# A change to a kernel

A Trainium2 kernel in raw Bass. Each change is traced through the code before it is run; then its result is given, and at the end why.

## The inputs

From the reference program:

~~~python
kernel_name = 'mk_early_fusion_embed_d1_tok_img1024_r4_a88a71'
~~~

The reference program's inputs, by name, type and shape:

~~~text
x: float32 [8, 64, 256, 4]
x_txt: int32 [8, 128]
L0_tok_Wq_w: float32 [64, 64]
L0_tok_Wq_b: float32 [64]
L0_tok_Wk_w: float32 [64, 64]
L0_tok_Wk_b: float32 [64]
L0_tok_Wv_w: float32 [64, 64]
L0_tok_Wv_b: float32 [64]
L0_tok_w_bias: float32 [256, 256]
L0_tok_out_w: float32 [256, 256]
L0_tok_out_b: float32 [256]
L0_tok_ln_g: float32 [256]
L0_tok_ln_b: float32 [256]
L0_tok_local_mask: bool [256, 256]
L0_txt_W_E: float32 [50257, 256]
L0_attn_Wq: float32 [256, 256]
L0_attn_bq: float32 [256]
L0_attn_Wk: float32 [256, 256]
L0_attn_bk: float32 [256]
L0_attn_Wv: float32 [256, 256]
L0_attn_bv: float32 [256]
L0_attn_Wo: float32 [256, 256]
L0_attn_bo: float32 [256]
L0_attn_emb_rel_k: float32 [1, 9, 16]
L0_attn_emb_rel_v: float32 [1, 9, 16]
L0_ffn_Wg: float32 [8, 256, 256]
L0_ffn_Wu: float32 [8, 256, 256]
L0_ffn_Wd: float32 [8, 256, 256]
L0_ffn_Wr: float32 [256, 8]
L0_ffn_temperature: float32 [1]
~~~

## The kernel

This version passes the check below. Parts that the changes do not touch are left out, as marked.

~~~python
from contextlib import ExitStack
import numpy as np
import concourse.bass as bass
from concourse import mybir
F32 = mybir.dt.float32
F32R = mybir.dt.float32r
BF16 = mybir.dt.bfloat16
I32 = mybir.dt.int32
U8 = mybir.dt.uint8
ALU = mybir.AluOpType
ACT = mybir.ActivationFunctionType
AX = mybir.AxisListType.X
P = 128
NB = 8
F, L, H = 64, 256, 4
E = H * F
KT = E // P
TXT = 128
T = L + TXT
TT = T // P
IT = L // P
AH, AD = 16, 16
WIN = 4
NJ = 2 * WIN + 1
NE = 8
# ... lines 26 to 28 left out
KST = SLOTS * AD
Q_PART = [0, 0, 1, 0, 2, 1]
K_PART = [0, 1, 0, 2, 0, 1]
BL = 32
WD_ = BL + 2 * WIN
ROW = WD_ * AH
BT = 64
WB = BT + 2 * WIN
ROWB = WB * AH
RJ = NJ * AH
# ... lines 39 to 43 left out
GRP = 4
PTS = 6
VC = AD + 1
EPS = 1e-5
ITEMS = AH * TT // 2
WINS = P // BL
# ... lines 50 to 61 stand in the diff
CENTER = float(np.float32(1.0 / np.e))
class Signal:
    def __init__(self, sem, n, unit=1, first=0):
        self.sem, self.n, self.unit, self.first = sem, n, unit, first
    def at(self, b, k):
        return b * (self.n * self.unit) + k * self.unit + self.first
def fusion_block(nc, a, out):
# ... lines 69 to 75 left out
    def sig(name, n, unit=1, first=0):
        return Signal(sem(name), n, unit, first)
    with ctx:
# ... lines 79 to 82 left out
        earlier = sb("earlier", [P, NE, NE])
# ... lines 84 to 87 left out
        out_w = sb("out_w", [P, KT, E])
        ln_g = sb("ln_g", [P, E])
        ln_b = sb("ln_b", [P, E])
        bv_all = sb("bv_all", [P, E])
        bo_all = sb("bo_all", [P, E])
        bq4 = sb("bq4", [P, KT])
        bk1 = sb("bk1", [P, KT])
        w_q = sb("w_q", [P, KT, E])
        w_k = sb("w_k", [P, KT, E])
        w_v = sb("w_v", [P, KT, E])
        w_o = sb("w_o", [P, KT, E])
        rel_k = sb("rel_k", [P, KT, NJ, AH])
        rel_v0 = sb("rel_v0", [P, AH, AD])
        rel_v1 = sb("rel_v1", [RJ - P, AH, AD])
        wg_hi = sb("wg_hi", [P, NE, KT, FI], F32R)
        wg_lo = sb("wg_lo", [P, NE, KT, FI], F32R)
        wu_hi = sb("wu_hi", [P, NE, KT, FI], F32R)
        wu_lo = sb("wu_lo", [P, NE, KT, FI], F32R)
        w_d = sb("w_d", [P, NE, FT, E])
        w_r = sb("w_r", [P, KT, NE])
        wr_hi = sb("wr_hi", [P, KT, NE], F32R)
        wr_lo = sb("wr_lo", [P, KT, NE], F32R)
# ... lines 110 to 112 left out
        txt_row = sb("txt_row", [P, E])
        hid = sb("hid", [P, TT, E])
# ... lines 115 to 121 left out
        o_sb = sb("o_sb", [P, AH // GRP, T])
        res = sb("res", [P, TT, E])
        x2_hi = sb("x2_hi", [P, KT, T], F32R)
        x2_lo = sb("x2_lo", [P, KT, T], F32R)
        wgt = sb("wgt", [P, TT, NE])
# ... lines 127 to 137 left out
        Z = sb("scratch", [P, ZF])
        def zone(start, *dims, rows=P):
            n = int(np.prod(dims))
            v = Z[0:rows, start:start + n]
            names = "abcd"[:len(dims)]
            if len(dims) > 1:
                v = v.rearrange(f"p ({' '.join(names)}) -> p {' '.join(names)}",
                                **{c: d for c, d in zip(names[1:], dims[1:])})
            return v
        p_t = zone(0, PTS, TT, TP)[:, :, :, PAD:PAD + T]
        ek, ekv = zone(0, IT, E), zone(512, IT, E)
        eq, dd, y_t = zone(1024, KT, L), zone(1536, KT, L), zone(2048, KT, L)
        xn = zone(4928, TT, E)
        xn_t = zone(5696, KT, T)
        qf, kf = zone(2304, KT, T), zone(3072, KT, T)
        rest = zone(4928, KT, T)
        rel_log = zone(3840, TT, RJ)
        parts = [Z[:, at:at + KT * T // 2].bitcast(BF16).rearrange("p (m t) -> p m t", m=KT)
# ... lines 156 to 163 stand in the diff
        rpair = zone(6720, TT, NE, NE)
        rpair2 = zone(6920, TT, NE, NE)
        emb_k_rows = zone(7640, NJ)
        emb_v_rows0, emb_v_rows1 = zone(7656, AD), zone(7672, AD)
        staged_w = [zone(n * NE // 2 * KT * FI, NE // 2, KT, FI) for n in range(2)]
        rel_log_b = Z[:, 4272:4272 + TT * RJ // 2].bitcast(BF16).rearrange("p (i r) -> p i r", i=TT)
        BAND_AT = ZF - TT * ROWB // 2
        band_t = Z[:, BAND_AT:ZF].bitcast(BF16).rearrange("p (i w h) -> p i w h", i=TT, h=AH)
# ... lines 172 to 177 stand in the diff
        d_band_s = nc.dram_tensor("d_band_s", [BAND], F32, kind="Internal").ap()
        d_band_w = nc.dram_tensor("d_band_w", [BAND], F32, kind="Internal").ap()
        def dram(t, offset, *dims):
            return bass.AP(tensor=t.tensor, offset=offset, ap=[list(d) for d in dims])
        loaded = [sem(f"loaded{g}") for g in range(3)]
# ... lines 183 to 214 left out
        win_done = sig("win_done", WINS * AH // 2)
        pv_done = sig("pv_done", AH // GRP)
        o_copied = sig("o_copied", AH // GRP)
        win_out = sig("win_out", 4, 16)
        relw_in = sig("relw_in", 3, 16)
# ... lines 220 to 227 stand in the diff
        res_ready = sig("res_ready", TT)
        ln3 = sig("ln3", 3 * TT)
        x2_pe, x2_hi_done, x2_lo_done = sig("x2_pe", 2), sig("x2_hi_done", 2), sig("x2_lo_done", 2)
        r_pe = sig("r_pe", 1)
        r_act = sig("r_act", 3)
        R_STEPS = 24
        r_dve = sig("r_dve", R_STEPS)
        gate_pe, up_pe = sig("gate_pe", NE * FT), sig("up_pe", NE * FT)
        silu_done = sig("silu_done", NE * FT)
        h_done = sig("h_done", NE * FT)
        down_pe = sig("down_pe", 2 * NE)
        acc_done = sig("acc_done", NE * TT, first=1)
        stored = sig("stored", 1, 16, first=16)
        units = [("gate", 0), ("up", 0), ("gate", 1), ("up", 1)]
        for e in range(NE):
            if e + 1 < NE:
                units += [("gate", 2 * e + 2), ("up", 2 * e + 2)]
            units += [("down", e, 0), ("down", e, 1)]
            if e + 1 < NE:
                units += [("gate", 2 * e + 3), ("up", 2 * e + 3)]
        after = {"up": "hidden", "down": "accumulate"}
# ... lines 249 to 251 left out
        def schedule(attention, ffn):
            left = list(units) if ffn else []
            steps = []
            late, owed = [], []
            seen = {"up": 0, "down": 0}
            def flush():
                while late:
                    steps.append(late.pop(0))
            def fill(n):
                for _ in range(min(n, len(left))):
# ... lines 262 to 268 stand in the diff
                        seen[unit[0]] += 1
# ... lines 270 to 276 stand in the diff
            for name, n in FILL_MIX:
                if name not in LATE_STEPS or ffn:
                    steps.append((name,))
                fill(n)
                if name == "mix_out" and not ffn:
                    steps.append(("prepare",))
            if not ffn:
                steps.append(("weights",))
            for n in range(ITEMS):
                steps.append(("maxima", n))
                fill(FILL_MAXIMA[n])
# ... lines 288 to 299 stand in the diff
                steps.append(("attend", n, dict(seen)))
                g, at = divmod(n - 7, 6)
                if g >= 0 and at < TT:
                    steps.append(("values", g, at, dict(seen)))
                if n >= 9 and (n - 9) % 6 == 0:
                    steps.append(("copy", (n - 9) // 6))
            last = AH // GRP - 1
            steps += [("values", last, i, dict(seen)) for i in range(TT)] + [("copy", last)]
            for name, n in FILL_OUT:
                steps.append((name,))
                fill(n)
            fill(len(left))
            flush()
# ... lines 313 to 319 stand in the diff
                part = parts.get(step[0])
                if part is not None:
                    part(f if step[0] in LATE_STEPS else b, *step[1:])
            for s in schedule(True, False):
                do(s, 0, None)
# ... lines 325 to 329 left out
        def acc_of(parts):
            return TT * (parts // 2) + 2 * (parts % 2)
# ... lines 332 to 335 left out
        def _(sp):
            groups = [[
# ... lines 338 to 343 left out
                (wkv[F:F + 1, 0:F], a["L0_tok_Wk_b"].unsqueeze(0)),
                (wkv[F:F + 1, F:2 * F], a["L0_tok_Wv_b"].unsqueeze(0)),
                (wq_t[0:F, :], a["tok_wq_t"]), (wq_t[F:F + 1, :], a["L0_tok_Wq_b"].unsqueeze(0)),
# ... lines 347 to 366 left out
            for r in range(P // AD):
                groups[2].append((emb_k_rows[AD * r:AD * (r + 1)],
                                  a["L0_attn_emb_rel_k"].rearrange("o j d -> d (o j)")))
            for j in range(NJ):
                rows = slice(AH * j, AH * (j + 1)) if j < P // AH else slice(0, AH)
                at = emb_v_rows0 if j < P // AH else emb_v_rows1
                groups[2].append((at[rows], dram(emb_v, j * AD, (0, AH), (1, AD))))
            def load(g):
                assert len(groups[g]) == N_LOADS[g]
                with nc.allow_non_contiguous_dma(reason="small bias and embedding columns, once"):
                    for dst, src in groups[g]:
                        sp.dma_start(dst, src).then_inc(loaded[g], 16)
            load(0)
            def mix_in(b):
# ... lines 381 to 405 left out
            def project_rel(b):
# ... lines 407 to 412 left out
                def stack(st, base, order):
                    for n in range(SLOTS):
                        sp.dma_start(
                            st[AD * n:AD * (n + 1)],
                            d_parts[base + order[n]].rearrange("(h d) t -> d h t", d=AD)
# ... lines 418 to 423 left out
                for c in range(P // BT):
                    sp.dma_start(
                        dram(d_band_t, c * BT * ROWB, (ROWB + AH, BT), (P * ROWB, TT), (1, RJ)),
# ... lines 427 to 437 left out
                for i in range(TT):
                    sp.dma_start(
                        dram(d_band_s, LEAD + (i * P) * (ROW + AH) - WIN * ROW + WIN * AH,
                             (ROW + AH, P), (ROW, NJ), (1, AH)),
                        rel_log[:, i].rearrange("p (j h) -> p j h", j=NJ)).then_inc(rel_s_out.sem, 16)
# ... lines 443 to 452 left out
            def weights(b):
                sp.wait_ge(proj_pe.sem, proj_pe.at(b, 10))
                sp.wait_ge(consts, N_CONSTS)
                for n in range(4):
                    half = slice(n % 2 * NE // 2, (n % 2 + 1) * NE // 2)
# ... lines 458 to 461 left out
            def negate(b, half, seen):
                sp.wait_ge(neg_act.sem, neg_act.at(b, half + 1))
                sp.wait_ge(neg_dve.sem, neg_dve.at(b, half + 1))
                sp.dma_start(d_neg[half].rearrange("i h t -> h i t"), neg_max[:]
                             ).then_inc(neg_out.sem, 16)
                sp.wait_ge(neg_out.sem, neg_out.at(b, half + 1))
                sp.dma_start(q_st[KST:KST + 2, half * AH // 2:(half + 1) * AH // 2], d_neg[half]
                             ).then_inc(neg_in[half].sem, 16)
            def windows_back(b):
                sp.wait_ge(win_done.sem, win_done.at(b, WINS * AH // 2))
                for c in range(P // BL):
                    sp.dma_start(
                        dram(d_band_w, LEAD + c * BPITCH, (ROW, BL), (P // BL * BPITCH, TT), (1, ROW)),
                        band_w[c * BL:(c + 1) * BL].rearrange("p i w h -> p i (w h)")
                    ).then_inc(win_out.sem, 16)
                sp.wait_ge(win_out.sem, win_out.at(b, 4))
                sp.wait_ge(pv_done.sem, pv_done.at(b, AH // GRP))
                for i in range(TT):
                    sp.dma_start(
                        rel_w[:, i].rearrange("p (j h) -> p j h", j=NJ),
                        dram(d_band_w, LEAD + (i * P) * (ROW + AH) - WIN * ROW + WIN * AH,
                             (ROW + AH, P), (ROW, NJ), (1, AH))).then_inc(relw_in.sem, 16)
            def store(f):
                sp.wait_ge(acc_done.sem, acc_done.at(f, NE * TT))
                sp.dma_start(out[f].rearrange("(i p) e -> p i e", p=P), res[:]).then_inc(stored.sem, 16)
            rounds(sp, {"mix_in": mix_in, "prepare": prepare, "project_rel": project_rel,
                        "weights": weights, "negate": negate, "turn_weights": windows_back,
# ... lines 489 to 491 left out
        def _(pe):
            def turn(dst, src, rows=P):
                return pe.transpose(dst, src, ident[0:rows, 0:rows])
            pe.wait_ge(loaded[0], 16 * N_LOADS[0])
            pe.wait_ge(ew_exp, 1)
            for si in range(IT):
                for ti in range(IT):
                    last = turn(S[:, si, ti * P:(ti + 1) * P],
                                Z[:, 1024 + ti * L + si * P:1024 + ti * L + (si + 1) * P])
                last.then_inc(ew_turned, 1)
            def mix_in(b):
# ... lines 503 to 515 left out
            def mix_sums(b):
# ... lines 517 to 519 left out
                for m in range(KT):
                    for i in range(IT):
                        mm = pe.matmul(O[:, m * L:(m + 1) * L], ek[:, i, m * P:(m + 1) * P],
# ... lines 523 to 530 left out
            def mix_out(b):
# ... lines 532 to 535 left out
                for i in range(IT):
                    for k in range(KT):
                        pe.matmul(S[:, 1, i * E:(i + 1) * E], y_t[:, k, i * P:(i + 1) * P], out_w[:, k, :],
                                  start=(k == 0), stop=False, skip_group_check=True)
                    for h in range(H):
                        mm = pe.matmul(S[:, 1, i * E + h * F:i * E + (h + 1) * F],
# ... lines 542 to 544 left out
            def turned(src, ready, steps, done, b, bank=0):
                pe.wait_ge(ready.sem, ready.at(b, steps))
                for k in range(KT):
                    for i in range(TT):
                        last = turn(S[:, bank + k, i * P:(i + 1) * P], src[:, i, k * P:(k + 1) * P])
                    last.then_inc(done.sem, 1)
            def turn_norm(b):
                turned(xn, ln2, 3 * TT, xt_pe, b)
            banks = [S[:, 2], S[:, 0], S[:, 1], O]
            def project_qk(b):
# ... lines 555 to 563 left out
            def project_rel(b):
                for i, copied in enumerate((2, 2, 4)):
                    pe.wait_ge(proj_act.sem, proj_act.at(b, copied))
                    for m in range(KT):
                        mm = pe.matmul(banks[i][:, 0:RJ], qf[:, m, i * P:(i + 1) * P],
# ... lines 569 to 571 left out
            def project_v(b):
                for i in range(TT):
                    pe.wait_ge(proj_act.sem, proj_act.at(b, 5 + i))
                    for k in range(KT):
                        mm = pe.matmul(banks[(3 + i) % 4][:, 0:E], xn_t[:, k, i * P:(i + 1) * P],
                                       w_v[:, k, :], start=(k == 0), stop=(k == KT - 1))
                    mm.then_inc(proj_pe.sem, 1)
            def maxima(b, n):
# ... lines 580 to 586 left out
                for l, (h, i) in enumerate(tiles_of(n)):
# ... lines 588 to 590 left out
                    for c in range(P // BT):
                        rows = slice(c * BT, (c + 1) * BT)
                        first, last = i * P + c * BT == 0, i * P + (c + 1) * BT == T
                        w0, w1 = (WIN if first else 0), (WB - WIN if last else WB)
# ... lines 595 to 603 left out
            def negate(b, half, seen):
                pe.wait_ge(max_done.sem, max_done.at(b, (half + 1) * ITEMS // 2))
                if seen["down"]:
                    pe.wait_ge(acc_done.sem, acc_done.at(b - 1, acc_of(seen["down"])))
                if half:
                    pe.wait_ge(neg_dve.sem, neg_dve.at(b, half))
                for i in range(TT):
                    last = turn(S[0:AH // 2, 5, i * P:(i + 1) * P],
                                maxima_sb[:, i, half * AH // 2:(half + 1) * AH // 2])
                last.then_inc(neg_pe.sem, 1)
            def negated(b, half):
                pe.wait_ge(neg_dve.sem, neg_dve.at(b, half + 1))
            def attend(b, n, seen):
# ... lines 617 to 621 left out
                if n == 2:
                    pe.wait_ge(neg_dve.sem, neg_dve.at(b, 2))
                    if seen["down"]:
                        pe.wait_ge(acc_done.sem, acc_done.at(b - 1, acc_of(seen["down"])))
                if n >= 3:
                    pe.wait_ge(exp_done.sem, exp_done.at(b, n - 2))
                for l, (h, i) in enumerate(tiles_of(n)):
# ... lines 629 to 631 left out
            def values(b, g, i, seen):
                if i == 0:
# ... lines 634 to 636 left out
                    elif seen["up"]:
                        pe.wait_ge(h_done.sem, h_done.at(b - 1, seen["up"]))
                for l in range(GRP):
                    h = GRP * g + l
                    mm = pe.matmul(S[32 * l:32 * l + VC, 6 + g % 2, 0:T], v_one[:, i, h, :],
                                   p_t[:, h % PTS, i, :], start=(i == 0), stop=(i == TT - 1),
# ... lines 643 to 677 stand in the diff
                for i in range(TT):
                    dst = D[:, i // 2, (i % 2) * E:(i % 2 + 1) * E]
                    for k in range(KT):
                        mm = pe.matmul(dst, attn_t[:, k, i * P:(i + 1) * P], w_o[:, k, :],
                                       start=(k == 0), stop=(k == KT - 1))
                    mm.then_inc(wo_pe.sem, 1)
            def turn_x2(b):
                turned(xn2, ln3, 3 * TT, x2_pe, b, 6)
            def router(b):
# ... lines 687 to 689 left out
                for i in range(TT):
                    n = 0
                    for xs, ws in ((x2_hi, wr_hi), (x2_hi, wr_lo), (x2_lo, wr_hi)):
                        for k in range(KT):
                            mm = pe.matmul(S[:, 5, i * NE:(i + 1) * NE], xs[:, k, i * P:(i + 1) * P],
# ... lines 695 to 697 left out
            def hidden_tile(f, n, dst, hi, lo, done, free):
# ... lines 699 to 702 left out
                for ws, xs in ((hi, x2_hi), (hi, x2_lo), (lo, x2_hi)):
                    for k in range(KT):
                        mm = pe.matmul(dst[:, 0:T], ws[:, e, k, m * P:(m + 1) * P], xs[:, k, :],
# ... lines 706 to 708 left out
            def gate(f, n):
                hidden_tile(f, n, G, wg_hi, wg_lo, gate_pe, silu_done)
            def up(f, n):
                hidden_tile(f, n, U, wu_hi, wu_lo, up_pe, h_done)
            def down(f, e, part):
# ... lines 714 to 717 left out
                if e:
                    pe.wait_ge(acc_done.sem, acc_done.at(f, acc_of(2 * e - 1 + part)))
                for i in ((0, 1), (2,))[part]:
                    for m in range(FT):
                        mm = pe.matmul(D[:, i // 2, (i % 2) * E:(i % 2 + 1) * E],
                                       hT[:, (FT * e + m) % 3, i * P:(i + 1) * P], w_d[:, e, m, :],
                                       start=(m == 0), stop=(m == FT - 1))
                mm.then_inc(down_pe.sem, 1)
            rounds(pe, {"mix_in": mix_in, "mix_sums": mix_sums, "mix_out": mix_out,
                        "turn_norm": turn_norm, "project_qk": project_qk, "project_rel": project_rel,
                        "project_v": project_v, "maxima": maxima, "weights_ready": weights_ready, "negate": negate,
                        "negated": negated, "attend": attend, "values": values, "turn_weights": turn_weights,
                        "turn_outputs": turn_outputs, "rel_values": rel_values, "turn_attn": turn_attn,
                        "residual": residual, "turn_x2": turn_x2, "router": router, "gate": gate,
                        "up": up, "down": down})
        @block.scalar
        def _(act):
            act.wait_ge(wb_masked, 1)
            nc.scalar.activation(zone(1024, IT, L), zone(0, IT, L), ACT.Exp).then_inc(ew_exp, 1)
            act.wait_ge(ew_turned, IT)
            nc.scalar.activation(ew_t[:], S[:, 0:IT, 0:L], ACT.Copy).then_inc(ew_ready, 1)
            def mix_in(b):
# ... lines 740 to 747 left out
            def prepare(b):
                act.wait_ge(loaded[2], 16 * N_LOADS[2])
                nc.scalar.activation(bq4[:], bq4[:], ACT.Copy, scale=AD ** -0.5).then_inc(consts, 1)
                nc.scalar.activation(wr_hi[:], w_r[:], ACT.Copy).then_inc(wr_high, 1)
            def turn_norm(b):
                if not later(b):
                    act.wait_ge(consts, N_CONSTS)
                for k in range(KT):
                    act.wait_ge(xt_pe.sem, xt_pe.at(b, k + 1))
                    nc.scalar.activation(xn_t[:, k], S[:, k, 0:T], ACT.Copy).then_inc(xt_act.sem, 1)
            banks = [S[:, 2], S[:, 0], S[:, 1], O]
            def project_qk(b):
                for n in range(4):
                    act.wait_ge(proj_pe.sem, proj_pe.at(b, n + 1))
                    dst, bias, scale = (qf, bq4, AD ** -0.5) if n < 2 else (kf, bk1, 1.0)
                    nc.scalar.activation(dst[:, n % 2], banks[n][:, 0:T], ACT.Identity,
                                         bias=bias[:, n % 2:n % 2 + 1], scale=scale
                                         ).then_inc(proj_act.sem, 1)
                    if n == 1:
                        act.wait_ge(proj_act.sem, proj_act.at(b, 2))
                        nc.scalar.activation(parts[0], qf, ACT.Copy).then_inc(proj_act.sem, 1)
            def project_rel(b):
                for i in range(TT):
                    act.wait_ge(proj_pe.sem, proj_pe.at(b, 5 + i))
                    nc.scalar.activation(rel_log[:, i], banks[i][:, 0:RJ], ACT.Copy
                                         ).then_inc(proj_act.sem, 1)
                act.wait_ge(proj_act.sem, proj_act.at(b, 5))
                nc.scalar.activation(parts[3], kf, ACT.Copy).then_inc(proj_act.sem, 1)
                act.wait_ge(proj_act.sem, proj_act.at(b, 8))
                nc.scalar.activation(rel_log_b, rel_log, ACT.Copy).then_inc(proj_act.sem, 1)
            def weights(b):
                for n in range(4):
                    hi = (wg_hi, wu_hi)[n // 2]
                    act.wait_ge(gu_loaded[n], 16)
                    nc.scalar.activation(hi[:, n % 2 * NE // 2:(n % 2 + 1) * NE // 2], staged_w[n % 2],
                                         ACT.Copy).then_inc(gu_high, 1)
            def negate(b, half, seen):
# ... lines 785 to 789 left out
                nc.scalar.activation(neg_max[:, 0], S[0:AH // 2, 5, 0:T], ACT.Copy, scale=-1.0
                                     ).then_inc(neg_act.sem, 1)
            def attend(b, n, seen):
# ... lines 793 to 796 left out
                if h >= PTS and n % 3 == 0:
                    act.wait_ge(pv_done.sem, pv_done.at(b, (h - PTS) // GRP + 1))
                    act.wait_ge(win_done.sem, win_done.at(b, WINS * ((h - PTS) // 2 + 1)))
                s0 = h % PTS
                dst = p_t[:, s0:s0 + 2, i, :] if h2 > h else p_t[:, s0, 0:2, :]
                c0 = 2 * (n % 3)
                nc.scalar.activation(dst, S[:, c0:c0 + 2, PAD:PAD + T], ACT.Exp).then_inc(exp_done.sem, 1)
            def copy(b, g):
                act.wait_ge(pv_done.sem, pv_done.at(b, g + 1))
                nc.scalar.activation(o_sb[:, g], S[:, 6 + g % 2, 0:T], ACT.Copy).then_inc(o_copied.sem, 1)
            def turn_weights(b):
# ... lines 808 to 814 stand in the diff
                    nc.scalar.activation(attn_t[:, k], S[:, k, 0:T], ACT.Copy).then_inc(at_act.sem, 1)
            def turn_x2(b):
                for k in range(KT):
                    act.wait_ge(x2_pe.sem, x2_pe.at(b, k + 1))
                    nc.scalar.activation(x2_hi[:, k], S[:, 6 + k, 0:T], ACT.Copy).then_inc(x2_hi_done.sem, 1)
            def router(b):
                act.wait_ge(r_pe.sem, r_pe.at(b, 1))
                nc.scalar.activation(rt[0], S[:, 5, 0:TT * NE].rearrange("p (i e) -> p i e", i=TT),
                                     ACT.Exp, scale=neg_temp[:]).then_inc(r_act.sem, 1)
                act.wait_ge(r_dve.sem, r_dve.at(b, R_DIST))
                nc.scalar.activation(rt[4], rt[3], ACT.Exp, scale=-1.0 / 0.1).then_inc(r_act.sem, 1)
                nc.scalar.activation(rt[5], rt[3], ACT.Exp, scale=-1.0 / 0.3).then_inc(r_act.sem, 1)
            def gate(f, n):
# ... lines 828 to 831 left out
            rounds(act, {"mix_in": mix_in, "prepare": prepare, "turn_norm": turn_norm,
                         "project_qk": project_qk, "project_rel": project_rel, "weights": weights,
                         "negate": negate, "attend": attend, "copy": copy, "turn_weights": turn_weights,
                         "turn_attn": turn_attn, "turn_x2": turn_x2, "router": router, "gate": gate})
        @block.vector
        def _(dve):
# ... lines 838 to 840 left out
            dve.memset(spare[:, 3:4], 0.0).then_inc(acc_done.sem, 1)
            dve.wait_ge(loaded[0], 16 * N_LOADS[0])
            dve.tensor_copy(zone(1024, IT, L), Z[:, 512:640].bitcast(U8).rearrange("p (i s) -> p i s", i=IT)
                            ).then_inc(mask_float, 1)
            dve.wait_ge(mask_float, 1)
            dve.tensor_tensor(zone(0, IT, L), zone(0, IT, L), zone(1024, IT, L), ALU.mult
# ... lines 847 to 858 left out
            def norm(b, sg, rooted, src, dst, tiles):
                dve.wait_ge(rooted.sem, rooted.at(b, 2))
                for i in range(tiles):
                    dve.tensor_scalar(dst(i), src(i), mv[:, i, 0:1], rstd[:, i:i + 1], ALU.subtract,
                                      ALU.mult).then_inc(sg.sem, 1)
            def mix_in(b):
                for i in range(IT):
                    dve.wait_ge(mix_act.sem, mix_act.at(b, i + 1))
                    dve.tensor_tensor(ekv[:, i].rearrange("p (h d) -> p h d", h=H),
                                      ek[:, i].rearrange("p (h d) -> p h d", h=H),
                                      S[:, i].rearrange("p (h c) -> p h c", h=H)[:, :, F:2 * F],
                                      ALU.mult).then_inc(mix_dve.sem, 1)
            def mix_sums(b):
                dve.wait_ge(mix_act.sem, mix_act.at(b, 3))
                dve.wait_ge(mix_pe.sem, mix_pe.at(b, 4))
                dve.scalar_tensor_tensor(dd.rearrange("p m t -> p (m t)"), eq.rearrange("p m t -> p (m t)"),
                                         1.0, O[:, 0:KT * L], ALU.add, ALU.mult).then_inc(mix_dve.sem, 1)
                dve.wait_ge(mix_dve.sem, mix_dve.at(b, 3))
                dve.reciprocal(dd, dd).then_inc(mix_dve.sem, 1)
                dve.wait_ge(mix_pe.sem, mix_pe.at(b, 5))
                dve.wait_ge(mix_dve.sem, mix_dve.at(b, 4))
                dve.tensor_tensor(y_t.rearrange("p m t -> p (m t)"), S[:, 0, 0:KT * L],
                                  dd.rearrange("p m t -> p (m t)"), ALU.mult).then_inc(mix_dve.sem, 1)
            def mixed(i):
                return S[:, 1, i * E:(i + 1) * E]
            def mix_out(b):
                dve.wait_ge(mix_pe.sem, mix_pe.at(b, 7))
                stats(b, mix_dve, 5, mixed, IT)
            def mix_norm(b):
                norm(b, mix_dve, mix_root, mixed, lambda i: hid[:, i], IT)
            def prepare(b):
                dve.wait_ge(loaded[2], 16 * N_LOADS[2])
                for m in range(KT):
                    dve.tensor_tensor(rel_k[:, m], emb_k_rows.unsqueeze(2).broadcast_to([P, NJ, AH]),
                                      head_of_row[:, m].unsqueeze(1).broadcast_to([P, NJ, AH]), ALU.mult
                                      ).then_inc(consts, 1)
                for dst, rows, n in ((rel_v0, emb_v_rows0, P), (rel_v1, emb_v_rows1, RJ - P)):
                    dve.tensor_tensor(dst[:], rows[0:n].unsqueeze(1).broadcast_to([n, AH, AD]),
                                      head_of_rel[0:n].unsqueeze(2).broadcast_to([n, AH, AD]), ALU.mult
                                      ).then_inc(consts, 1)
                dve.reciprocal(neg_temp[:], neg_temp[:]).then_inc(temp_inverse, 1)
                dve.wait_ge(temp_inverse, 1)
                dve.tensor_scalar(neg_temp[:], neg_temp[:], -1.0, None, ALU.mult).then_inc(consts, 1)
# ... lines 902 to 905 left out
            def norm_stats(b):
                dve.wait_ge(hid_ready.sem, hid_ready.at(b, 5))
                stats(b, ln2, 0, lambda i: hid[:, i], TT)
            def turn_norm(b):
                norm(b, ln2, ln2_root, lambda i: hid[:, i], lambda i: xn[:, i], TT)
            banks = [O, S[:, 2], S[:, 0]]
            def project_rel(b):
                for n, (src, p3) in enumerate(((qf, parts[0:3]), (kf, parts[3:6]))):
# ... lines 914 to 922 left out
            def project_v(b):
                for i in range(TT):
                    dve.wait_ge(proj_pe.sem, proj_pe.at(b, 8 + i))
                    dve.tensor_tensor(v_one[:, i, :, 0:AD],
                                      banks[i][:, 0:E].rearrange("p (h d) -> p h d", h=AH),
                                      bv_all[:].rearrange("p (h d) -> p h d", h=AH), ALU.add
                                      ).then_inc(v_done.sem, 1)
            def maxima(b, n):
                dve.wait_ge(max_pe.sem, max_pe.at(b, n + 1))
                (h, i), (h2, _) = tiles_of(n)
                dst = maxima_sb[:, i, h:h + 2] if h2 > h else maxima_sb[:, 0:2, h]
                c0 = 2 * (n % 2)
                dve.tensor_reduce(dst, S[:, c0:c0 + 2, PAD:PAD + T], AX, ALU.max).then_inc(max_done.sem, 1)
            def negate(b, half, seen):
                dve.wait_ge(neg_act.sem, neg_act.at(b, half + 1))
                dve.scalar_tensor_tensor(neg_max[:, 1], S[0:AH // 2, 5, 0:T], -1.0, neg_max[:, 0],
                                         ALU.mult, ALU.subtract).then_inc(neg_dve.sem, 1)
            def attend(b, n, seen):
# ... lines 941 to 944 left out
                for c in range(P // BL):
                    rows = slice(c * BL, (c + 1) * BL)
                    at = 2 * (n % 3) * 512 + PAD + i * P + c * BL - WIN
                    win = bass.AP(tensor=S, offset=S[rows].offset + at,
                                  ap=[[S[rows].ap[0][0], BL], [512 if h2 > h else 512 + P, 2], [1, WD_]])
# ... lines 950 to 968 stand in the diff
                for i in range(TT):
                    dve.wait_ge(wo_pe.sem, wo_pe.at(b, max(i + 1, 2)))
                    src = D[:, i // 2, (i % 2) * E:(i % 2 + 1) * E]
                    dve.tensor_tensor(res[:, i], src, hid[:, i], ALU.add).then_inc(res_ready.sem, 1)
                dve.wait_ge(res_ready.sem, res_ready.at(b, TT))
                stats(b, ln3, 0, lambda i: res[:, i], TT)
            def turn_x2(b):
# ... lines 976 to 980 left out
            def stepper(b, k):
                def step(ins):
                    k[0] += 1
                    ins.then_inc(r_dve.sem, 1)
                    dve.wait_ge(r_dve.sem, r_dve.at(b, k[0]))
                return step
            ex, inh, zone_, dist, w, fb, rank, fbw = rt[0:8]
            def router(b):
                k = [0]
                step = stepper(b, k)
                dve.wait_ge(r_act.sem, r_act.at(b, 1))
                step(dve.tensor_scalar(inh, ex, 1.0, None, ALU.add))
                step(dve.reciprocal(inh, inh))
                step(dve.tensor_scalar(dist, inh, CENTER, None, ALU.subtract))
                step(dve.scalar_tensor_tensor(dist, dist, -1.0, dist, ALU.mult, ALU.max))
# ... lines 996 to 1010 stand in the diff
                step(dve.tensor_tensor(rpair, other, own, ALU.is_equal))
                step(dve.tensor_tensor(rpair, rpair, low, ALU.mult))
# ... lines 1013 to 1018 stand in the diff
                step(dve.reciprocal(rt[8][:, :, 0], rt[8][:, :, 0]))
                step(dve.tensor_tensor(fbw, fbw, each(rt[8][:, :, 0]), ALU.mult))
                dve.memset(spare[:, 0:1], 0.0)
                step(dve.copy_predicated(w, each(rsum.bitcast(I32)), fbw))
                step(dve.tensor_reduce(rt[8][:, :, 1], w, AX, ALU.add))
                step(dve.tensor_scalar(rt[8][:, :, 1], rt[8][:, :, 1], 1e-8, None, ALU.max))
                step(dve.reciprocal(rt[8][:, :, 1], rt[8][:, :, 1]))
                step(dve.tensor_tensor(wgt[:], w, each(rt[8][:, :, 1]), ALU.mult))
                assert k[0] == R_STEPS
            def hidden(f, n):
# ... lines 1029 to 1032 left out
                dve.tensor_tensor(hT[:, n % 3], silu[:], U[:, 0:T], ALU.mult).then_inc(h_done.sem, 1)
            def accumulate(f, e, part):
                dve.wait_ge(down_pe.sem, down_pe.at(f, 2 * e + part + 1))
                if e and part == 0:
                    dve.wait_ge(acc_done.sem, acc_done.at(f, TT * e))
                for i in ((0, 1), (2,))[part]:
                    dve.scalar_tensor_tensor(res[:, i], D[:, i // 2, (i % 2) * E:(i % 2 + 1) * E],
                                             wgt[:, i, e:e + 1], res[:, i], ALU.mult, ALU.add
                                             ).then_inc(acc_done.sem, 1)
# ... lines 1042 to 1049 stand in the diff
            for n, (dst, value) in enumerate(((one, 1.0), (eps, EPS), (neg_half, -0.5),
                                              (root_e, float(E) ** 0.5))):
                nc.gpsimd.memset(dst[:], value).then_inc(pool_consts, 1)
            nc.gpsimd.memset(v_one[:], 1.0).then_inc(pool_consts, 1)
            nc.gpsimd.memset(Z[:, NE * KT * FI:4928], 0.0).then_inc(pool_consts, 1)
# ... lines 1055 to 1057 left out
            def root(b, stats, steps, done, tiles):
                pool.wait_ge(stats.sem, stats.at(b, steps))
                nc.gpsimd.tensor_tensor(rstd[:, 0:tiles], mv[:, 0:tiles, 1], eps[:].broadcast_to([P, tiles]),
                                        ALU.add).then_inc(done.sem, 1)
                pool.wait_ge(done.sem, done.at(b, 1))
                nc.gpsimd.tensor_tensor(rstd[:, 0:tiles], rstd[:, 0:tiles],
                                        neg_half[:].broadcast_to([P, tiles]), ALU.pow
                                        ).then_inc(done.sem, 1)
            def mix_in(b):
# ... lines 1067 to 1069 left out
                nc.gpsimd.tensor_tensor(spare[:, 1:2], one[:], one[:], ALU.mult)
# ... lines 1071 to 1073 left out
            def mix_sums(b):
# ... lines 1075 to 1077 left out
                nc.gpsimd.tensor_tensor(hid[:, IT], txt_row[:], root_e[:].broadcast_to([P, E]), ALU.mult
                                        ).then_inc(hid_ready.sem, 1)
            def mix_out(b):
                root(b, mix_dve, 5 + 2 * IT, mix_root, IT)
            def mix_norm(b):
                if not later(b):
                    pool.wait_ge(loaded[1], 16 * N_LOADS[1])
                for i in range(IT):
                    pool.wait_ge(mix_dve.sem, mix_dve.at(b, 5 + 2 * IT + 1 + i))
                    nc.gpsimd.tensor_tensor(hid[:, i], hid[:, i], ln_g[:], ALU.mult).then_inc(hid_ready.sem, 1)
                    pool.wait_ge(hid_ready.sem, hid_ready.at(b, 2 + 2 * i))
                    nc.gpsimd.tensor_tensor(hid[:, i], hid[:, i], ln_b[:], ALU.add).then_inc(hid_ready.sem, 1)
            def norm_stats(b):
                root(b, ln2, 2 * TT, ln2_root, TT)
            def project_rel(b):
# ... lines 1093 to 1095 left out
                nc.gpsimd.tensor_tensor(hid[:], hid[:], bo_all[:].unsqueeze(1).broadcast_to([P, TT, E]),
                                        ALU.add).then_inc(hid_bo.sem, 1)
            def weights(b):
                for n in range(4):
                    hi, lo = ((wg_hi, wg_lo), (wu_hi, wu_lo))[n // 2]
                    half = slice(n % 2 * NE // 2, (n % 2 + 1) * NE // 2)
# ... lines 1102 to 1105 left out
            def attend(b, n, seen):
# ... lines 1107 to 1115 left out
                for c in range(P // BL):
                    rows = slice(c * BL, (c + 1) * BL)
                    if c or pair:
                        pool.wait_ge(win_done.sem, win_done.at(b, WINS * pair + c))
# ... lines 1120 to 1124 left out
                    nc.gpsimd.tensor_tensor(
                        band_w[rows, :, :, 2 * pair:2 * pair + 2].rearrange("p i w h -> p h i w"), win,
                        one[rows].unsqueeze(2).unsqueeze(3).broadcast_to([BL, 2, TT, WD_]), ALU.mult
                    ).then_inc(win_done.sem, 1)
            def residual(b):
# ... lines 1130 to 1162 left out
~~~

## The check

Each version is built for the chip and then run in the instruction-level simulator with its race detector on. The run must end, and the outputs must be finite and agree with the reference within bounds. A version can fail by a data race, a semaphore race, a deadlock, NaN or inf, wrong values, a read of memory that it has not written, or a refusal by the build. The simulator fills memory that was never written with NaN and refuses most reads of bytes that still belong to an earlier tile.

## Change 1, to the kernel above

~~~diff
--- before.py
+++ after.py
@@ -50,12 +50,12 @@
 N_LOADS = (9, 4, 13 + P // AD + NJ)
 N_ZERO = 7
 N_CONSTS = 8
-FILL_MIX = [("residual", 0), ("mix_in", 0), ("turn_x2", 0), ("mix_sums", 0), ("router", 1), ("mix_out", 2),
-            ("router_rest", 2), ("mix_norm", 3), ("norm_stats", 2), ("turn_norm", 2), ("project_qk", 2),
-            ("project_rel", 1), ("project_v", 11)]
+FILL_MIX = [("residual", 0), ("mix_in", 0), ("turn_x2", 0), ("mix_sums", 0), ("router", 1), ("mix_out", 1),
+            ("router_zone", 1), ("mix_norm", 1), ("router_rank", 1), ("norm_stats", 1), ("router_pick", 1),
+            ("turn_norm", 2), ("project_qk", 2), ("project_rel", 1), ("project_v", 11)]
 FILL_MAXIMA = [1, 1, 0] * 8
 FILL_NEGATE = 4
-FILL_OUT = [("turn_outputs", 2), ("turn_weights", 3), ("rel_values", 5), ("turn_attn", 0)]
+FILL_OUT = [("turn_outputs", 2), ("turn_weights", 3), ("rel_values", 2), ("turn_attn", 3)]
 R_DIST = 4
 ZONE_LO = float(np.float32(0.5 - np.log(4.0 / 3.0)))
 ZONE_HI = 0.5
@@ -156,8 +156,8 @@
                  for at in range(0, 6 * KT * T // 2, KT * T // 2)]
         rel_w = zone(0, TT, RJ)
         rwt0, rwt1 = zone(512, T), zone(896, T, rows=RJ - P)
-        attn, attn_t = zone(1280, TT, E), zone(4800, KT, T)
-        rden = zone(2048, TT, AH)
+        attn, rden = zone(5568, TT, E), zone(6336, TT, AH)
+        attn_t = zone(4800, KT, T)
         xn2 = zone(5600, TT, E)
         rt = [zone(6400 + 32 * i, TT, NE) for i in range(9)]
         rsum = zone(6700, TT)
@@ -172,6 +172,7 @@
         S = ps("S", [P, 8, 512])
         O, G, U = S[:, 3], S[:, 6], S[:, 7]
         D = S[:, 4:6]
+        REL_TILES = ((0, S[:, 0, 0:E]), (1, S[:, 2, 0:E]), (2, O[:, 0:E]))
         d_parts = nc.dram_tensor("d_parts", [6, E, T], BF16, kind="Internal").ap()
         d_neg = nc.dram_tensor("d_neg", [2, 2, AH // 2, T], BF16, kind="Internal").ap()
         d_band_t = nc.dram_tensor("d_band_t", [T * ROWB], BF16, kind="Internal").ap()
@@ -220,8 +221,7 @@
         rw_pe, rw_act = sig("rw_pe", 2), sig("rw_act", 2)
         ot_pe = sig("ot_pe", TT)
         or_pe = sig("or_pe", TT)
-        att_dve = sig("att_dve", 3 * TT)
-        att_mid = sig("att_mid", TT)
+        att_dve = sig("att_dve", 3 * TT + 1)
         at_pe, at_act = sig("at_pe", 2), sig("at_act", 2)
         wo_pe = sig("wo_pe", TT)
         hid_bo = sig("hid_bo", 1)
@@ -262,7 +262,7 @@
                     unit = left.pop(0)
                     flush()
                     if owed and unit[0] == "down" and unit[2]:
-                        steps.append(("negated", owed.pop()))
+                        steps.append(owed.pop())
                     steps.append(unit)
                     if unit[0] in after:
                         late.append((after[unit[0]],) + unit[1:])
@@ -270,7 +270,7 @@
             if not attention:
                 steps += [("residual",), ("turn_x2",), ("router",)]
                 fill(3)
-                steps += [("router_rest",)]
+                steps += [("router_zone",), ("router_rank",), ("router_pick",)]
                 fill(len(left))
                 flush()
                 return steps + [("store",)]
@@ -288,12 +288,12 @@
                 if n == ITEMS // 2 + 1:
                     flush()
                     steps.append(("negate", 0, dict(seen)))
-                    owed.append(0)
+                    owed.append(("negated", 0))
             if not ffn:
                 steps.append(("weights_ready",))
             flush()
             steps.append(("negate", 1, dict(seen)))
-            owed[:] = [1]
+            owed[:] = [("negated", 1)]
             fill(FILL_NEGATE)
             flush()
             for n in range(ITEMS):
@@ -313,7 +313,7 @@
             if ffn:
                 steps.append(("store",))
             return steps
-        LATE_STEPS = ("residual", "turn_x2", "router", "router_rest", "gate", "up", "down", "hidden",
+        LATE_STEPS = ("residual", "turn_x2", "router", "router_zone", "router_rank", "router_pick", "gate", "up", "down", "hidden",
                       "accumulate", "store")
         def rounds(engine, parts):
             def do(step, b, f):
@@ -643,35 +643,29 @@
                                    skip_group_check=True)
                 if i == TT - 1:
                     mm.then_inc(pv_done.sem, 1)
-            def turn_weights(b):
-                pe.wait_ge(relw_in.sem, relw_in.at(b, TT))
-                for i in range(TT):
-                    last = turn(O[:, i * P:(i + 1) * P], rel_w[:, i, 0:P])
-                last.then_inc(rw_pe.sem, 1)
-                for i in range(TT):
-                    last = turn(S[0:RJ - P, 0, i * P:(i + 1) * P], rel_w[:, i, P:RJ])
-                last.then_inc(rw_pe.sem, 1)
             def turn_outputs(b):
                 pe.wait_ge(o_copied.sem, o_copied.at(b, AH // GRP))
-                for i in (1, 2):
+                for i in range(TT):
                     for g in range(AH // GRP):
                         last = turn(S[:, i, g * P:(g + 1) * P], o_sb[:, g, i * P:(i + 1) * P])
                     last.then_inc(ot_pe.sem, 1)
+            def turn_weights(b):
+                pe.wait_ge(att_dve.sem, att_dve.at(b, 2 * TT + 1))
+                for i in range(TT):
+                    last = turn(O[:, i * P:(i + 1) * P], rel_w[:, i, 0:P])
+                last.then_inc(rw_pe.sem, 1)
+                for i in range(TT):
+                    last = turn(S[0:RJ - P, 1, i * P:(i + 1) * P], rel_w[:, i, P:RJ])
+                last.then_inc(rw_pe.sem, 1)
             def rel_values(b):
                 pe.wait_ge(rw_act.sem, rw_act.at(b, 2))
-                for g in range(AH // GRP):
-                    last = turn(S[:, 0, g * P:(g + 1) * P], o_sb[:, g, 0:P])
-                last.then_inc(ot_pe.sem, 1)
-                for n, i in enumerate((1, 2, 0)):
-                    if n:
-                        pe.wait_ge(att_dve.sem, att_dve.at(b, 3 * (n - 1) + 1))
-                    pe.matmul(O[:, 0:E], rwt0[:, i * P:(i + 1) * P],
-                              rel_v0[:].rearrange("p h d -> p (h d)"), start=True, stop=False)
-                    pe.matmul(O[:, 0:E], rwt1[:, i * P:(i + 1) * P],
-                              rel_v1[:].rearrange("p h d -> p (h d)"), start=False, stop=True
-                              ).then_inc(or_pe.sem, 1)
+                for i, dst in REL_TILES:
+                    pe.matmul(dst, rwt0[:, i * P:(i + 1) * P], rel_v0[:].rearrange("p h d -> p (h d)"),
+                              start=True, stop=False)
+                    pe.matmul(dst, rwt1[:, i * P:(i + 1) * P], rel_v1[:].rearrange("p h d -> p (h d)"),
+                              start=False, stop=True).then_inc(or_pe.sem, 1)
             def turn_attn(b):
-                turned(attn, att_dve, 3 * TT, at_pe, b)
+                turned(attn, att_dve, 3 * TT + 1, at_pe, b)
             def residual(b):
                 pe.wait_ge(at_act.sem, at_act.at(b, 2))
                 pe.wait_ge(acc_done.sem, acc_done.at(b - 1, NE * TT))
@@ -808,7 +802,7 @@
                 act.wait_ge(rw_pe.sem, rw_pe.at(b, 1))
                 nc.scalar.activation(rwt0, O[:, 0:T], ACT.Copy).then_inc(rw_act.sem, 1)
                 act.wait_ge(rw_pe.sem, rw_pe.at(b, 2))
-                nc.scalar.activation(rwt1, S[0:RJ - P, 0, 0:T], ACT.Copy).then_inc(rw_act.sem, 1)
+                nc.scalar.activation(rwt1, S[0:RJ - P, 1, 0:T], ACT.Copy).then_inc(rw_act.sem, 1)
             def turn_attn(b):
                 for k in range(KT):
                     act.wait_ge(at_pe.sem, at_pe.at(b, k + 1))
@@ -950,19 +944,25 @@
                     band = (band_s[rows, i, :, h:h + 2].rearrange("p w h -> p h w") if h2 > h
                             else band_s[rows, 0:2, :, h])
                     dve.tensor_tensor(win, win, band, ALU.add).then_inc(sc_add.sem, 1)
+            def turn_outputs(b):
+                dve.wait_ge(win_done.sem, win_done.at(b, WINS * 6))
+                for i in range(TT):
+                    dve.wait_ge(ot_pe.sem, ot_pe.at(b, i + 1))
+                    heads = S[:, i].rearrange("p (h d) -> p h d", h=AH)
+                    dve.reciprocal(rden[:, i], heads[:, :, AD]).then_inc(att_dve.sem, 1)
+                    dve.wait_ge(att_dve.sem, att_dve.at(b, 2 * i + 1))
+                    dve.tensor_tensor(attn[:, i].rearrange("p (h d) -> p h d", h=AH), heads[:, :, 0:AD],
+                                      rden[:, i].unsqueeze(2).broadcast_to([P, AH, AD]), ALU.mult
+                                      ).then_inc(att_dve.sem, 1)
+            def turn_weights(b):
+                dve.wait_ge(relw_in.sem, relw_in.at(b, TT))
+                by_j = rel_w.rearrange("p i (j h) -> p i j h", j=NJ)
+                dve.tensor_tensor(by_j, by_j, rden.unsqueeze(2).broadcast_to([P, TT, NJ, AH]), ALU.mult
+                                  ).then_inc(att_dve.sem, 1)
             def rel_values(b):
-                for n, i in enumerate((1, 2, 0)):
+                for n, (i, rel) in enumerate(REL_TILES):
                     dve.wait_ge(or_pe.sem, or_pe.at(b, n + 1))
-                    dve.wait_ge(ot_pe.sem, ot_pe.at(b, n + 1))
-                    heads = S[:, i].rearrange("p (h d) -> p h d", h=AH)
-                    dve.tensor_copy(attn[:, i], O[:, 0:E]).then_inc(att_dve.sem, 1)
-                    dve.reciprocal(rden[:, i], heads[:, :, AD]).then_inc(att_dve.sem, 1)
-                    dve.wait_ge(att_dve.sem, att_dve.at(b, 3 * n + 2))
-                    av = attn[:, i].rearrange("p (h d) -> p h d", h=AH)
-                    dve.tensor_tensor(av, av, heads[:, :, 0:AD], ALU.add).then_inc(att_mid.sem, 1)
-                    dve.wait_ge(att_mid.sem, att_mid.at(b, n + 1))
-                    dve.tensor_tensor(av, av, rden[:, i].unsqueeze(2).broadcast_to([P, AH, AD]), ALU.mult
-                                      ).then_inc(att_dve.sem, 1)
+                    dve.tensor_tensor(attn[:, i], attn[:, i], rel, ALU.add).then_inc(att_dve.sem, 1)
             def residual(b):
                 dve.wait_ge(stored.sem, stored.at(b - 1, 1))
                 dve.wait_ge(hid_bo.sem, hid_bo.at(b, 1))
@@ -996,15 +996,16 @@
                 assert k[0] == R_DIST
                 step(dve.tensor_scalar(zone_, inh, ZONE_HI, None, ALU.is_le))
                 step(dve.scalar_tensor_tensor(zone_, inh, ZONE_LO, zone_, ALU.is_ge, ALU.mult))
-            def router_rest(b):
-                k = [R_DIST + 2]
-                step = stepper(b, k)
-                def each(x):
-                    return x.unsqueeze(2).broadcast_to([P, TT, NE])
+            def each(x):
+                return x.unsqueeze(2).broadcast_to([P, TT, NE])
+            def router_zone(b):
+                step = stepper(b, [R_DIST + 2])
                 dve.wait_ge(r_act.sem, r_act.at(b, 3))
                 step(dve.tensor_tensor(w, w, zone_, ALU.mult))
                 step(dve.tensor_reduce(rsum, w, AX, ALU.add))
                 step(dve.tensor_scalar(rsum, rsum, 1e-8, None, ALU.is_lt))
+            def router_rank(b):
+                step = stepper(b, [R_DIST + 5])
                 other = fb.unsqueeze(2).broadcast_to([P, TT, NE, NE])
                 own = fb.unsqueeze(3).broadcast_to([P, TT, NE, NE])
                 low = earlier[:].unsqueeze(1).broadcast_to([P, TT, NE, NE])
@@ -1013,6 +1014,9 @@
                 step(dve.tensor_tensor(rpair2, other, own, ALU.is_gt))
                 step(dve.tensor_tensor(rpair, rpair, rpair2, ALU.add))
                 step(dve.tensor_reduce(rank, rpair, AX, ALU.add))
+            def router_pick(b):
+                k = [R_DIST + 10]
+                step = stepper(b, k)
                 step(dve.scalar_tensor_tensor(fbw, rank, 2.0, fb, ALU.is_lt, ALU.mult))
                 step(dve.tensor_reduce(rt[8][:, :, 0], fbw, AX, ALU.add))
                 step(dve.tensor_scalar(rt[8][:, :, 0], rt[8][:, :, 0], 1e-8, None, ALU.max))
@@ -1042,8 +1046,10 @@
             rounds(dve, {"mix_in": mix_in, "mix_sums": mix_sums, "mix_out": mix_out, "mix_norm": mix_norm,
                          "prepare": prepare, "norm_stats": norm_stats, "turn_norm": turn_norm,
                          "project_rel": project_rel, "project_v": project_v, "maxima": maxima,
-                         "negate": negate, "attend": attend, "rel_values": rel_values, "residual": residual,
-                         "turn_x2": turn_x2, "router": router, "router_rest": router_rest,
+                         "negate": negate, "attend": attend, "turn_outputs": turn_outputs,
+                         "turn_weights": turn_weights, "rel_values": rel_values, "residual": residual,
+                         "turn_x2": turn_x2, "router": router, "router_zone": router_zone,
+                         "router_rank": router_rank, "router_pick": router_pick,
                          "hidden": hidden, "accumulate": accumulate})
         @block.gpsimd
         def _(pool):
~~~

### Trace

1. Hunks in order.
- FILL_MIX splits `router_rest` into `router_zone`, `router_rank` and `router_pick` and changes the fills. FILL_OUT fills change.
- `attn` moves to 5568 and `rden` to 6336 in Z.
- `REL_TILES` names banks 0, 2 and 3.
- `att_dve` counts 3*TT+1 = 10, and `att_mid` goes.
- `owed` holds tuples. The ffn-only schedule and LATE_STEPS take the new names.
- PE: `turn_outputs` comes first with all three tiles; `turn_weights` waits on `att_dve` and uses bank 1 for the tail; `rel_values` uses three banks; `turn_attn` waits 10.
- ACT reads `rwt1` from bank 1.
- DVE gains `turn_outputs` and `turn_weights`, has a shorter `rel_values`, and runs the router in three parts.

2. Router counts. `router` ends at R_DIST+2 = 6. Zone does 3 steps, to 9 = R_DIST+5. Rank does is_equal, mult, is_gt, add and reduce, to 14 = R_DIST+10. Pick does 10 steps (fbw, reduce, max, reciprocal, mult, copy_predicated, reduce, max, reciprocal, wgt), to 24 = R_STEPS. The assert holds and every wait names the true count. `each` now sits in the enclosing scope, and `other`, `own` and `low` are used only in rank.

3. Is `wgt` written before the first accumulate? Units are g0,u0,g1,u1,g2,u2,d(0,0). Fills through norm_stats are router 1, mix_out 1, zone 1, mix_norm 1, rank 1, norm_stats 1: six units, up to u2. The fill after `router_pick` takes d(0,0), so its accumulate follows pick on DVE, and pick's last step waits for itself. Closed.

4. Do router bytes survive until pick? `rt[2]` to `rt[8]` span 6464..6680, `rsum` 6700, `rpair` 6720..6912, `rpair2` 6920..7112. `xn_t` (5696..6464) covers only `rt[0]` and `rt[1]`, unused after `router`, and is written after turn_norm anyway. The newly crossed steps mix_norm and norm_stats write `hid`, `stat`, `mv`, `rstd` and `spare`. Band loads in project_rel follow turn_norm data that DVE produces after pick.

5. Fill totals. Before the maxima: 1+1+1+1+1+1+1+2+2+1+11 = 23, then 16, then 4 = 43 of 48 (before the change, 46). Indices 4+6e onwards are g,u,d0,d1,g,u. Units 39..42 are u13,g14,u14,d(6,0). Left for the output part: d(6,1),g15 after turn_outputs; u15,d(7,0),d(7,1) after turn_weights. The later fills find nothing.

6. Is `negated` now late? `owed = [("negated", 1)]` pops only at d(6,1), after attention. It protects bank 5 from part-1 downs; d(6,0) writes `D[:, 0]`, bank 4. Attend n=2 reaches bank 5 only after `pe.wait_ge(neg_dve.sem, neg_dve.at(b, 2))`. For half 0: by n=13, 23+10 = 33 units are out. The next part-1 down is index 37, d(5,1), at n=21, and it pops its wait first. Closed.

7. Attention banks against the pending FFN. Seen values become up 15, down 13. acc_of(13) = 18+2 = 20, the completed accumulate(6,0) count, flushed before attend. `values` waits for h_done 15, whose hidden is also flushed. Both are reachable.

8. Can d(6,1) and g15 collide with attention banks? d(6,1) writes bank 5, last holding attend n=23 scores; g15 writes bank 6, u15 bank 7. PE has passed `o_copied.at(b, 4)`; those copies wait for pv_done. That the last exp precedes the last values rests on waits in left-out lines, needed already for the probabilities. d(6,1) also waits acc_of(12) = 18. d(7,0) waits acc_of(13) = 20 and d(7,1) waits acc_of(14) = 21. hT slot 0 (n=12, then n=15): d(6,1) precedes hidden15 in the list; that wait is in left-out lines.

9. `attn` at 5568..6336 and `rden` at 6336..6384 against `p_t`. PAD and TP are left out; TP = 392 is assumed from T plus 4 each side. A slot is 1176, so slot 4 is 4704..5880 and slot 5 is 5880..7056. The last occupants are heads 10 and 11, pair 5. Does DVE overwrite them early? Pool window reads: `dve.wait_ge(win_done.sem, win_done.at(b, WINS * 6))` = 24 covers pairs 0..5. PE reads: `ot_pe` follows `o_copied` 4, hence pv_done 4. Pairs 6 and 7 use slots 0..3, ending at 4704. `rt` starts at 6400, and `attn_t` ends at 5568 exactly. Closed.

10. DVE `turn_outputs`, banks 0, 1, 2. PE turns tile i, increments, and DVE reads bank i while PE writes bank i+1. The reciprocal makes 2i+1 (1, 3, 5), the wait is the same, and the multiply makes 2i+2. Each has one PSUM tensor input, and `rden` is SBUF.

11. DVE `turn_weights`. `relw_in.at(b, 3)` covers the three loads. `rden` tile 2 was awaited at 5. The shapes [P,3,9,16] need three free dimensions, which fit the three-dimensional patterns. The increment is number 7, and PE waits 2*TT+1 = 7. That also says bank 1 has been read before `S[0:RJ-P, 1]` is written. The DMA into 0..432 still waits for win_done 32 and pv_done 4 in `windows_back`.

12. ACT reads bank 3 while PE writes bank 1, then bank 1. PE waits rw_act 2 before banks 0, 2 and 3 are written. Banks 0 and 2 had their DVE reads finished by count 7. Each matmul pair opens with start=True in its own bank, so no pair clears another's bits.

13. DVE `rel_values` reads `attn` written by the same engine, and the Trainium skill's VectorE page says program order is not enough there. Is there a wait? `or_pe` 1 comes from PE after rw_act and rw_pe, whose turns followed att_dve 7, and the last `attn` write is number 6. The chain orders it. Three adds reach 10, and turned waits 10.

14. Values: formerly (rel + heads)*rden. Now heads*rden + (rel_w*rden) @ rel_v. rden is per token and head, and rel_w is indexed (token, j, head), with rel_v keeping each head in its own columns. This is equal up to rounding.

15. Deadlock. SP windows_back needs pool windows and pv_done, both earlier. DVE turn_weights waits on SP only; PE turn_weights on DVE; ACT on PE. accumulate(6,1) precedes it on DVE and needs d(6,1), already issued. accumulate(7,1) is flushed at the end and nothing in between needs it. No cycle.

16. Next round. `xn2` at 5600 overlays `attn`; DVE writes it after wo_pe, which follows at_act and so the reads of `attn`. `turned` writes banks 0 and 1 after count 10, when bank 0's add is done. Left-out mix_in lines could name `att_dve` or `att_mid`; they cannot be judged.

17. Weighing. Counts, banks and zones all close. The riskiest new access is the `attn` write into probability slots 4 and 5 before the last windows finish, closed by the win_done 24 wait together with ot_pe. Remaining doubt is in unseen waits, above all with gate 15 and up 15 moved past attention. The forecast is a pass.

Verdict before the run: it passes the check (chance of passing: 86 in 100).

### Result

The version passed the check.

## Why change 1 passed

A near version failed with a data race:

~~~text
RaceCondition: Single-core race (core 0)
WRITE(scratch) without proper synchronization with prior op READ(scratch) which is Pool instruction #56, but this WRITE is only synchronized with Pool instructions through #48.
Prior Instruction I-3774 :  PL TensorTensor wait:S[win_done]>=27 out=[dt.float32@band_w_set+184332:[[1920, 32], [1, 2], [16, 120]]] in=[dt.float32@scratch_set+786528:[[8192, 32], [1176, 2], [520, 3], [1, 40]], dt.float32@one_set+96:[[1, 32], [0, 2], [0, 3], [0, 40]]] op=AluOpType.mult  update:S[win_done]++1
[cut]
~~~

From that version to this one (the hunks that bear on the fault; 8 others are left out):

~~~diff
--- before.py
+++ after.py
@@ -157,6 +157,6 @@
         rel_w = zone(0, TT, RJ)
         rwt0, rwt1 = zone(512, T), zone(896, T, rows=RJ - P)
-        attn, attn_t = zone(1280, TT, E), zone(4800, KT, T)
-        rden = zone(2048, TT, AH)
+        attn, rden = zone(5568, TT, E), zone(6336, TT, AH)
+        attn_t = zone(4800, KT, T)
         xn2 = zone(5600, TT, E)
         rt = [zone(6400 + 32 * i, TT, NE) for i in range(9)]
@@ -955,4 +946,5 @@
                     dve.tensor_tensor(win, win, band, ALU.add).then_inc(sc_add.sem, 1)
             def turn_outputs(b):
+                dve.wait_ge(win_done.sem, win_done.at(b, WINS * 6))
                 for i in range(TT):
                     dve.wait_ge(ot_pe.sem, ot_pe.at(b, i + 1))
~~~

The easiest place to break is DVE's early write of `attn` and `rden` over probability slots that Pool still reads as windows. The rule comes from the code and the message: such a write needs a wait that covers Pool's reads, on Pool's `win_done` itself or on something that follows it, as `relw_in` does.

This version puts them at 5568..6384, over slots 4 and 5 only. Heads 10 and 11, pair 5, use those last. `dve.wait_ge(win_done.sem, win_done.at(b, WINS * 6))` asks for 24, which is pairs 0 to 5. Pairs 6 and 7 read slots 0 to 3, ending at 4704. PE's reads are covered through `pv_done`, `o_copied` and `ot_pe`.

The near version kept `attn` at 1280 and `rden` at 2048, inside slot 1, and had no such wait. Its message names a Pool read waiting for `win_done` 27: pair 6, c = 3, slots 0 and 1. In slot 1 that read starts at column 1272 for 40 columns. The racing write is likely the multiply into `attn[:, 0]` at 1280. `ot_pe` orders PE and ACT, and Pool only as far as ACT's own last wait in `attend`, `win_done` 20 (pairs 0 to 4). That fits the message: Pool #48 is eight instructions before #56, the window that makes count 28.

The old kernel wrote 1280 only in `rel_values`, after `rw_act`, `relw_in` and so all 32 windows. Address and wait belong together: a wait for 24 with the old address would still leave pair 6 open (not run).

On a chip. No chip run of this version is shown, and a pass in the simulator leaves that open.

The trace in hindsight. The forecast was right. Step 9 decided it: it tied slots 4 and 5 to pair 5 and the count 24 to pairs 0 to 5. Step 9 assumed TP = 392; the message's strides 1176 and 520 (392 + 128) confirm it. Step 8, on the last exp and on `hT` slot 0, and step 16, on `mix_in`, rested on left-out lines. The pass settles these for the simulator's check.

To carry over. When a write into reused scratch moves ahead of a step whose waits used to cover it, list every engine that still reads those columns, and check that the new wait's count reaches the last reader of exactly those slots.
